# A change to a kernel

A Trainium2 kernel in raw Bass. Each change is traced through the code before it is run; then its result is given, and at the end why.

## The inputs

From the reference program:

~~~python
kernel_name = 'mk_vit_tower_cls_d1_tok_img256_r4_722f26'
~~~

The reference program's inputs, by name, type and shape:

~~~text
x: float32 [4, 64, 128, 64]
cls_tok: float32 [1, 1, 64]
L0_tok_W: float32 [64, 1152]
L0_attn_Wq: float32 [64, 64]
L0_attn_bq: float32 [64]
L0_attn_Wk: float32 [64, 64]
L0_attn_bk: float32 [64]
L0_attn_Wv: float32 [64, 64]
L0_attn_bv: float32 [64]
L0_attn_beta: float32 [2]
L0_ffn_Wg: float32 [64, 8]
L0_ffn_bg: float32 [8]
L0_ffn_W1: float32 [8, 64, 256]
L0_ffn_b1: float32 [8, 256]
L0_ffn_W2: float32 [8, 256, 64]
L0_ffn_b2: float32 [8, 64]
~~~

## The kernel

This version passes the check below. Parts that the changes do not touch are left out, as marked.

~~~python
from contextlib import ExitStack
import numpy as np
import concourse.bass as bass
from concourse import mybir
F32 = mybir.dt.float32
F16 = mybir.dt.float16
ALU = mybir.AluOpType
ACT = mybir.ActivationFunctionType
AX_X = mybir.AxisListType.X
B, C, T, V = 4, 64, 128, 64
PATCH, STRIDE = 16, 8
NP = T // STRIDE
NBLK = NP + 1
NF = 2 * (PATCH // 2 + 1)
D = 64
SEQ = V * NP
TILES = SEQ // 128
# ... lines 18 to 32 left out
def build(nc, x, cls_tok, wf, wqk, wv, beta, wg, bg, w1, b1, w2, b2,
          dft, ident, qtab, ktab, negmask, before, sel, out):
    ctx = ExitStack()
    with ctx:
        def sb(name, shape, dt=F32):
            return ctx.enter_context(nc.sbuf_tensor(name, shape, dt))
        def sem(name):
            return ctx.enter_context(nc.semaphore(name))
        xs = sb("xs", [128, B * XB])
        def later(first, n):
            assert first + n <= B * XB
            return xs[:, first:first + n]
        AD, AE = ALL * D, ALL * E * E
        P32 = later(4 * SEQ, 2 * SEQ).rearrange("p (r n) -> p r n", r=2)
        Phi, Plo = (later(2 * SEQ * k, 2 * SEQ).bitcast(F16).rearrange("p (r n) -> p r n", r=4) for k in range(2))
        hid_first = later(0, 4 * SEQ).rearrange("p (r n) -> p r n", r=4)
        wspread = later(4 * SEQ, 2 * SEQ).rearrange("p (r n) -> p r n", r=2)
        own = 6 * SEQ
        diff = later(own + AD, AE).rearrange("p (t e f) -> p t e f", e=E, f=E)
        equal = later(own + AD + AE, AE).rearrange("p (t e f) -> p t e f", e=E, f=E)
        wcur = later(own + AD + 2 * AE, AD // 2).bitcast(F16).rearrange("p (t g e) -> p t g e", g=2, e=32)
# ... lines 54 to 60 stand in the diff
        dft_sb = sb("dft_sb", [OG * NF, OG * PATCH])
        G = sb("G", [128, 4, 2, 64])
        parts = sb("parts", [128, SEQ])
        FH = parts[:, :].bitcast(F16)
        fold = sb("fold", [128, D])
        fold16 = sb("fold16", [128, D], F16)
        wp_sb = sb("wp_sb", [128, 3 * D])
        WPh = sb("WPh", [128, 3 * D], F16)
        WPl = sb("WPl", [128, 3 * D], F16)
        bp_sb = sb("bp_sb", [128, 3 * D])
        bias16 = sb("bias16", [128, 3 * D], F16)
        ones16 = sb("ones16", [128, 512], F16)
        h_tok = sb("h_tok", [128, B * TILES + 1, D])
        centred = sb("centred", [128, TILES + 1, D])
        squares = sb("squares", [128, TILES + 1, D])
        n32 = sb("n32", [128, TILES + 1, D])
        nt16 = sb("nt16", [128, TILES + 1, 2 * D], F16)
        stats = sb("stats", [128, 5, TILES + 1])
# ... lines 79 to 136 left out
        ps = ctx.enter_context(nc.psum_tensor("ps", [128, 8, 512], F32))
        def banks(first, count=1):
            return ps[:, first:first + count, :].rearrange("p b n -> p (b n)")
# ... lines 140 to 166 left out
        tok_done = sem("tok_done")
        tok_copied = sem("tok_copied")
        n1_squared = sem("n1_squared")
        n1_sumsq = sem("n1_sumsq")
        n1_var = sem("n1_var")
        n1_rstd = sem("n1_rstd")
        n1_scaled = sem("n1_scaled")
        n1_hi = sem("n1_hi")
        n1_lo = sem("n1_lo")
        cls_hi = sem("cls_hi")
        cls_lo = sem("cls_lo")
        proj_w_hi = sem("proj_w_hi")
# ... lines 179 to 185 stand in the diff
        ln_sumsq = sem("ln_sumsq")
        ln_var = sem("ln_var")
        ln_rstd = sem("ln_rstd")
        ln_done = sem("ln_done")
        norm_T = sem("norm_T")
        xT_copied = sem("xT_copied")
        qk_done = sem("qk_done")
# ... lines 193 to 199 stand in the diff
        k_hi = sem("k_hi")
        k_lo = sem("k_lo")
        v_done = sem("v_done")
        v_lo = sem("v_lo")
        side_full = [sem("side_full0"), sem("side_full1")]
        side_free = [sem("side_free0"), sem("side_free1")]
        m_ready = sem("m_ready")
        mcls_max = sem("mcls_max")
        first_full = sem("first_full")
        first_free = sem("first_free")
        mcls_ready = sem("mcls_ready")
        score_done = sem("score_done")
# ... lines 212 to 324 left out
                engine.dma_start(to[:, FIRST:NP, :], src[:, FIRST:NP, :]).then_inc(x_landed[b], 16)
            else:
                engine.dma_start(to[:, 0:NP, :], src).then_inc(x_landed[b], 16)
        def blocks_of(b):
            return xs[:, b * XB:(b + 1) * XB].rearrange("p (j q v) -> p j q v", q=4, v=V)
        def last_step(b):
            return blocks_of(b)[64:128, NP - 1, 3:4, :].broadcast_to([64, 4, V])
        def norm_banks(k):
            return banks(6 if k == B else 4, 2)
        def value_bank(b):
            return {B - 2: 2, B - 1: 6}.get(b, 4)
        def row_of(b, k):
# ... lines 337 to 344 stand in the diff
            return 2 * (t % 4) + t // 4
        def first_pair(i):
            return 2 if i in (1, 3, 6) else 6
        block = ctx.enter_context(nc.Block())
        @block.sync
        def _(sp):
            sp.dma_start(wf_sb[:, :, :], wf.rearrange("p (r n) -> p r n", n=128)).then_inc(emb_w_landed, 16)
            load_half(sp, 0, 0)
            for g in range(2):
                sp.dma_start(wp_sb[64 * g:64 * g + 64, 0:2 * D], wqk[0:D, :]).then_inc(proj_w_landed, 16)
                sp.dma_start(wp_sb[64 * g:64 * g + 64, 2 * D:3 * D], wv[0:D, :]).then_inc(proj_w_landed, 16)
            sp.wait_ge(bias_cleared, 1)
# ... lines 357 to 385 left out
            with sp.Fori(0, B - 1) as b:
                sp.wait_ge(tokens_done, b + 1)
                sp.dma_start(out[bass.ds(b, 1), 1:SEQ + 1, :].rearrange("a (i p) d -> p (a i) d", p=128),
                             h_tok[:, bass.ds(b * TILES, TILES), :]).then_inc(stored, 16)
            for k in range(2):
                sp.wait_ge(tokens_done, B + k)
                sp.dma_start(out[B - 1, 1 + 512 * k:513 + 512 * k, :].rearrange("(i p) d -> p i d", p=128),
                             h_tok[:, (B - 1) * TILES + 4 * k:(B - 1) * TILES + 4 * k + 4, :]).then_inc(stored, 16)
            sp.wait_ge(stored, 16 * (B + 2))
        @block.scalar
        def _(act):
# ... lines 397 to 400 left out
            act.dma_start(h_tok[0:CROWS, B * TILES, :], cls_tok[0].broadcast_to([CROWS, D])).then_inc(cls_landed, 16)
            act.dma_start(qtab_sb[96:128, :], qtab).then_inc(aug_landed, 16)
            act.dma_start(qcol[96:128, 0:1], beta).then_inc(aug_landed, 16)
            act.dma_start(qcol[96:128, 1:2], negmask).then_inc(aug_landed, 16)
            load_half(act, 1, 1)
            act.wait_ge(emb_w_summed, 1)
            for o, m, summed in G_PARTS:
                nc.scalar.activation(G[64:128, :, :, o:o + m], summed(1), ACT.Copy).then_inc(emb_w_ready, 1)
            def square(k, rows, tiles):
                act.wait_ge(ln_centred, k + 1)
                nc.scalar.activation(squares[0:rows, 0:tiles, :], centred[0:rows, 0:tiles, :], ACT.Square, scale=D ** -0.5).then_inc(ln_squared, 1)
            def copy_parts(b):
                act.wait_ge(emb_done, b + 1)
# ... lines 414 to 427 stand in the diff
            def take_transposed(k, n):
                act.wait_ge(norm_T, k + 1)
                nc.scalar.activation(xT[:, 0:n], norm_banks(k)[:, 0:n], ACT.Copy).then_inc(xT_copied, 1)
            def project_queries_hi(k, cols, n):
                act.wait_ge(qk_done, k + 1)
                nc.scalar.activation(QB[0:64, cols], banks(6, 2)[0:64, 0:n], ACT.Copy, scale=QSCALE / WSCALE).then_inc(q_hi, 1)
            def project_keys_hi(k, cols, n):
                act.wait_ge(qk_done, k + 1)
                nc.scalar.activation(KB[64:128, cols], banks(6, 2)[64:128, 0:n], ACT.Copy, scale=1 / WSCALE).then_inc(k_hi, 1)
            def project_hi(k, cols, n):
                project_queries_hi(k, cols, n)
                project_keys_hi(k, cols, n)
            def last_columns(h):
                return slice((B - 1) * SEQ + 512 * h, (B - 1) * SEQ + 512 * h + 512)
            def project_last_hi(h):
                act.wait_ge(qk_done, B + 1 + h)
                nc.scalar.activation(QB[0:64, last_columns(h)], ps[0:64, 6 + h, :], ACT.Copy, scale=QSCALE / WSCALE).then_inc(q_hi, 1)
                nc.scalar.activation(KB[64:128, last_columns(h)], ps[64:128, 6 + h, :], ACT.Copy, scale=1 / WSCALE).then_inc(k_hi, 1)
            def project_hi_again(k, cols):
                act.wait_ge(q_hi, k + 1)
                nc.scalar.activation(QA[0:64, cols], QB[0:64, cols], ACT.Copy).then_inc(hi_again, 1)
                act.wait_ge(k_hi, k + 1)
                nc.scalar.activation(KA[0:64, cols], KB[64:128, cols], ACT.Copy).then_inc(hi_again, 1)
            def values_hi(b):
                act.wait_ge(v_done, b + 2)
                nc.scalar.activation(Vh[:, b * TILES:(b + 1) * TILES, 0:D], ps[:, value_bank(b), :].rearrange("p (t d) -> p t d", d=D),
                                     ACT.Copy, scale=1 / WSCALE).then_inc(v_hi, 1)
# ... lines 455 to 459 left out
            nc.scalar.activation(WPh[:, :], wp_sb[:, :], ACT.Copy, scale=WSCALE).then_inc(proj_w_hi, 1)
            nc.scalar.activation(bias16[:, :], bp_sb[:, :], ACT.Copy, scale=WSCALE).then_inc(proj_w_hi, 1)
# ... lines 462 to 465 left out
            nc.scalar.activation(Vc[:, 0:D], ps[0:CROWS, 4, 0:D], ACT.Copy, scale=1 / WSCALE).then_inc(v_hi, 1)
            copy_parts(0)
            load_half(act, 3, 1)
            square_first(0)
            take_tokens(0)
            split_high(0)
            def split_weights():
                act.wait_ge(ffn_w_landed, 96)
                nc.scalar.activation(WA[:, :], w1f[:, 0:E * H], ACT.Copy, scale=WSCALE).then_inc(w1_hi, 1)
                act.wait_ge(gate_w_landed, 64)
                nc.scalar.activation(GA[:, :], wgf[:, :], ACT.Copy, scale=WSCALE).then_inc(w1_hi, 1)
                act.wait_ge(b2_landed, 64)
                nc.scalar.activation(B2A[:, :, :], b2f[:, :, :], ACT.Copy).then_inc(b2_hi, 1)
            for b in range(1, B - 1):
# ... lines 480 to 483 left out
                square_first(b)
# ... lines 485 to 490 left out
            def row_of_maxima(b):
                for k in range(2):
                    act.wait_ge(side_full[k], side(b, "row", k))
                    row, bank = row_of(b, k)
                    nc.scalar.activation(QA[64:65, b * SEQ + 512 * k:b * SEQ + 512 * k + 512], ps[row:row + 1, bank, :],
                                         ACT.Copy).then_inc(side_free[k], 1)
# ... lines 497 to 499 left out
            def exponentials(b):
                for t in range(TILES):
                    act.wait_ge(score_done, b * TILES + t + 1)
                    act.wait_ge(hi_used, b * TILES + t + 1)
                    nc.scalar.activation(Phi[:, t % PART_RING, :], banks(2 * (t % 2), 2), ACT.Exp).then_inc(phi_done, 1)
                    if b == 0 and t == 0:
                        project_keys_hi(B - 1, batch_cols(B - 2), SEQ)
                    elif b == 0 and t == TILES - 2:
                        split_high(B - 1)
                    elif b == B - 1 and t == 3:
                        square(N2, 128, TILES)
                    elif b == B - 1 and t == TILES - 2:
                        class_exponentials()
                    elif b == B - 1 and t == TILES - 1:
                        take_norm(0)
                    if b * TILES + t >= P_RING:
                        act.wait_ge(*low_of(*divmod(b * TILES + t - P_RING, TILES)))
                    nc.scalar.activation(P32[:, t % P_RING, :], banks(2 * (t % 2), 2), ACT.Exp).then_inc(exp_done, 1)
# ... lines 518 to 524 stand in the diff
                        project_last_hi(0)
                        project_last_hi(1)
                    if t == TILES - 2 and b < B - 1:
                        row_of_maxima(b + 1)
                        class_key(b + 1)
                    if b == B - 2 and t == TILES - 1:
                        values_hi(B - 1)
            def class_exponentials():
                act.wait_ge(consts_set, 5)
                act.wait_ge(cq_scored, 1)
                nc.scalar.activation(Pz32[:, :], ps[:, 6, 0:B * TILES], ACT.Exp).then_inc(cq_exp, 1)
                nc.scalar.activation(diagonal(Pzh), ps[:, 6, 0:B * TILES].rearrange("p (b t) -> p b t", b=B), ACT.Exp).then_inc(cq_exp, 1)
                nc.scalar.activation(Pzc[:, :], ps[0:1, 6, B * TILES:B * TILES + B], ACT.Exp).then_inc(cq_exp, 1)
            def take_norm(c):
                act.wait_ge(n2_T, c + 1)
                nc.scalar.activation(FA[:, tokens_of(c)], banks(6, 2)[:, 0:128 * tile_count(c)], ACT.Copy).then_inc(f_hi, 1)
            def take_weights(c):
                act.wait_ge(w1_lo, 4)
                act.wait_ge(wT_done, c + 1)
                nc.scalar.activation(weights_of(c), ps[:, 6, :] if c < B else ps[0:64, 6, 0:B], ACT.Copy).then_inc(wT_copied, 1)
# ... lines 545 to 547 left out
            def copy_spread(b, p):
# ... lines 549 to 551 left out
                nc.scalar.activation(wspread[:, p % 2, :], banks(6, 2), ACT.Copy).then_inc(spread_copied, 1)
# ... lines 553 to 558 left out
            def gelu(b, x):
# ... lines 560 to 564 left out
                nc.scalar.activation(hid(x), banks(2 * (x % 2), 2), ACT.Gelu,
                                     bias=b1_sb[:, n:n + 1], scale=1.0 / WSCALE).then_inc(gelu_done, 1)
# ... lines 567 to 602 left out
            act.wait_ge(ocls_step, 4)
            act.dma_start(out[:, 0, :], h_tok[0:B, B * TILES, :]).then_inc(stored, 16)
        @block.vector
        def _(dve):
            nc.vector.memset(h_tok[:, B * TILES, :], 0.0).then_inc(clstok_cleared, 1)
            nc.vector.memset(b2f[:, :, :], 0.0).then_inc(b2_cleared, 1)
            nc.vector.memset(QA[64:96, :], 0.0).then_inc(ones_set, 1)
            nc.vector.memset(Vh[:, :, D:D + 1], 1.0).then_inc(ones_set, 1)
            nc.vector.memset(Vl[:, :, D:D + 1], 0.0).then_inc(ones_set, 1)
            nc.vector.memset(Vc[:, D:D + 1], 1.0).then_inc(ones_set, 1)
            dve.wait_ge(ident_landed, 16)
            nc.vector.tensor_copy(ident16[:, :], ic[:, 0:128]).then_inc(ident16_set, 1)
            nc.vector.tensor_tensor(fold[:, :], ic[:, 0:D], ic[:, D:2 * D], ALU.add).then_inc(ident16_set, 1)
# ... lines 616 to 624 stand in the diff
            def pad(b):
                dve.wait_ge(x_landed[b], 32)
                for h in range(2):
                    nc.vector.tensor_copy(blocks_of(b)[64 * h:64 * h + 64, NP, :, :], last_step(b)).then_inc(padded, 1)
            def spread(a, shape):
                return a.unsqueeze(2).broadcast_to(shape)
            def norm_centre(k, src, rows, tiles):
                r, s = slice(0, rows), slice(0, tiles)
                nc.vector.tensor_reduce(stats[r, 0, s], src, AX_X, ALU.add).then_inc(ln_sum, 1)
                dve.wait_ge(ln_sum, k + 1)
                nc.vector.scalar_tensor_tensor(centred[r, s, :], spread(stats[r, 0, s], [rows, tiles, D]), -1.0 / D, src,
                                               ALU.mult, ALU.add).then_inc(ln_centred, 1)
            def norm_variance(k, rows, tiles):
                r, s = slice(0, rows), slice(0, tiles)
                dve.wait_ge(ln_squared, k + 1)
                nc.vector.tensor_reduce(stats[r, 2, s], squares[r, s, :], AX_X, ALU.add).then_inc(ln_sumsq, 1)
            def norm_scale(k, rows, tiles, to):
                r, s = slice(0, rows), slice(0, tiles)
                dve.wait_ge(ln_rstd, k + 1)
                nc.vector.tensor_tensor(to, centred[r, s, :], spread(stats[r, 4, s], [rows, tiles, D]), ALU.mult).then_inc(ln_done, 1)
            dve.wait_ge(cls_landed, 16)
            norm_centre(0, h_tok[0:CROWS, B * TILES:ALL, :], CROWS, 1)
            norm_variance(0, CROWS, 1)
            norm_scale(0, CROWS, 1, n32[0:CROWS, 0:1, :])
            dve.wait_ge(ln_done, 1)
            nc.vector.tensor_copy(nt16[0:CROWS, 0, 0:D], n32[0:CROWS, 0, :]).then_inc(cls_hi, 1)
            dve.wait_ge(cls_hi, 1)
            nc.vector.tensor_tensor(nt16[0:CROWS, 0, D:2 * D], n32[0:CROWS, 0, :], nt16[0:CROWS, 0, 0:D], ALU.subtract).then_inc(cls_lo, 1)
            pad(0)
            dve.wait_ge(proj_w_hi, 2)
            nc.vector.scalar_tensor_tensor(WPl[:, :], wp_sb[:, :], WSCALE, WPh[:, :], ALU.mult, ALU.subtract).then_inc(proj_w_lo, 1)
            nc.vector.scalar_tensor_tensor(bias16[32:64, :], bp_sb[32:64, :], WSCALE, bias16[32:64, :], ALU.mult, ALU.subtract).then_inc(proj_w_lo, 1)
            dve.wait_ge(aug_landed, 48)
            nc.vector.tensor_scalar(qtab_sb[96:128, :], qtab_sb[96:128, :], qcol[96:128, 0:1], None, ALU.mult).then_inc(qaug_scaled, 1)
# ... lines 659 to 661 left out
            nc.vector.scalar_tensor_tensor(QA[96:128, 0:SEQ], qhi[96:128, 0:SEQ], qcol[96:128, 1:2],
                                           qtab_sb[96:128, 0:SEQ], ALU.mult, ALU.add).then_inc(qaug_ready, 1)
            nc.vector.scalar_tensor_tensor(QA[96:128, CLS:COLS], qhi[96:128, SEQ:SEQ + B], qcol[96:128, 1:2],
                                           qtab_sb[96:128, SEQ:SEQ + B], ALU.mult, ALU.add).then_inc(qaug_ready, 1)
# ... lines 666 to 673 left out
            def project_queries_low(k, cols, n):
                dve.wait_ge(q_hi, k + 1)
                nc.vector.scalar_tensor_tensor(QB[64:128, cols], banks(6, 2)[0:64, 0:n], QSCALE / WSCALE, QB[0:64, cols],
                                               ALU.mult, ALU.subtract).then_inc(q_lo, 1)
            def project_keys_low(k, cols, n):
                dve.wait_ge(k_hi, k + 1)
                nc.vector.scalar_tensor_tensor(KB[0:64, cols], banks(6, 2)[64:128, 0:n], 1 / WSCALE, KB[64:128, cols],
                                               ALU.mult, ALU.subtract).then_inc(k_lo, 1)
# ... lines 682 to 684 left out
            def project_last_low(h):
                cols = slice((B - 1) * SEQ + 512 * h, (B - 1) * SEQ + 512 * h + 512)
                dve.wait_ge(q_hi, B + 1 + h)
                nc.vector.scalar_tensor_tensor(QB[64:128, cols], ps[0:64, 6 + h, :], QSCALE / WSCALE, QB[0:64, cols],
                                               ALU.mult, ALU.subtract).then_inc(q_lo, 1)
                dve.wait_ge(k_hi, B + 1 + h)
                nc.vector.scalar_tensor_tensor(KB[0:64, cols], ps[64:128, 6 + h, :], 1 / WSCALE, KB[64:128, cols],
                                               ALU.mult, ALU.subtract).then_inc(k_lo, 1)
            def third_values_hi():
                dve.wait_ge(v_done, B)
                nc.vector.tensor_scalar(Vh[:, (B - 2) * TILES:(B - 1) * TILES, 0:D], ps[:, value_bank(B - 2), :].rearrange("p (t d) -> p t d", d=D),
                                        1 / WSCALE, None, ALU.mult).then_inc(v_hi_third, 1)
            def values_low(b):
                if b == B - 2:
                    dve.wait_ge(v_hi_third, 1)
                else:
                    dve.wait_ge(v_hi, b + 2 if b < B - 2 else b + 1)
                tiles = slice(b * TILES, (b + 1) * TILES)
                nc.vector.scalar_tensor_tensor(Vl[:, tiles, 0:D], ps[:, value_bank(b), :].rearrange("p (t d) -> p t d", d=D), 1 / WSCALE,
                                               Vh[:, tiles, 0:D], ALU.mult, ALU.subtract).then_inc(v_lo, 1)
# ... lines 705 to 720 stand in the diff
                dve.wait_ge(n1_hi, b + 1)
                nc.vector.tensor_tensor(nt16[:, 0:TILES, D:2 * D], n32[:, 0:TILES, :], nt16[:, 0:TILES, 0:D], ALU.subtract).then_inc(n1_lo, 1)
            def first_class_scores():
                dve.wait_ge(first_full, 1)
                nc.vector.tensor_copy(mpart[:, :, 2], ps[:, 1, 0:TILES]).then_inc(mcls_max, 1)
                nc.vector.tensor_copy(mcls[:, 2:3], ps[:, 1, TILES:TILES + 1]).then_inc(first_free, 1)
            def first_maxima(i):
                dve.wait_ge(first_full, 2 + i)
                pair = first_pair(i)
# ... lines 730 to 743 stand in the diff
            split_low(1)
            for i in range(1, 4):
# ... lines 746 to 753 stand in the diff
            split_low(2)
            for i in range(6, TILES):
                first_maxima(i)
            def class_key(b):
                dve.wait_ge(side_full[0], side(b, "class", 0))
                dve.wait_ge(ckey_less, b)
                nc.vector.tensor_copy(mpart[:, :, 2], ps[:, 6, 0:TILES]).then_inc(side_free[0], 1)
            def class_key_rows(b):
                dve.wait_ge(side_full[0], side(b, "key", 0) + (b == B - 1))
                if b:
                    dve.wait_ge(hi_used, PART_RING + (b - 1) * TILES + CLASS_AT[b - 1] + 2)
                nc.vector.tensor_copy(ckeyT[:, :], ps[0:CROWS, 6, 0:128]).then_inc(side_free[0], 1)
# ... lines 766 to 770 left out
            def all_maxima(b):
# ... lines 772 to 779 left out
                nc.vector.tensor_tensor(ckey[:, 0, :], mpart[:, :, 2], mneg[:, :], ALU.add).then_inc(ckey_less, 1)
# ... lines 781 to 793 left out
            def normalise(b):
# ... lines 795 to 798 left out
                for i in range(TILES):
                    tokens = h_tok[:, b * TILES + i, :]
                    last = nc.vector.scalar_tensor_tensor(tokens, sums[:, i // 4, i % 4, 0:D], rden[:, i:i + 1], tokens, ALU.mult, ALU.add)
                last.then_inc(acc_free, 1)
            def second_centre(c, tiles=TILES):
                dve.wait_ge(acc_free, c + 2)
                norm_centre(N2 + c, h_tok[:, c * TILES:c * TILES + tiles, :], 128, tiles)
            def second_scale(c, tiles=TILES):
                norm_scale(N2 + c, 128, tiles, n32[:, 0:tiles, :])
# ... lines 808 to 810 left out
                nc.vector.tensor_copy(nt16[:, 0:tiles, 0:D], n32[:, 0:tiles, :]).then_inc(n2_hi, 1)
                dve.wait_ge(n2_hi, c + 1)
                nc.vector.tensor_tensor(nt16[:, 0:tiles, D:2 * D], n32[:, 0:tiles, :], nt16[:, 0:tiles, 0:D], ALU.subtract).then_inc(n2_lo, 1)
# ... lines 814 to 819 left out
            def gate_ranks(q):
# ... lines 821 to 825 left out
                step(q, 1, nc.vector.scalar_tensor_tensor(lg, ps[:, gate_bank(q), 0:E * n].rearrange("p (t e) -> p t e", e=E), 1.0 / WSCALE,
                                                          bg_sb[:, :].unsqueeze(1).broadcast_to([128, n, E]), ALU.mult, ALU.add))
# ... lines 828 to 831 left out
                step(q, 5, nc.vector.scalar_tensor_tensor(flat(equal), flat(diff), 0.0, before_sb[:, :].unsqueeze(1).broadcast_to([128, n, E * E]),
                                                          ALU.is_equal, ALU.mult))
                step(q, 6, nc.vector.scalar_tensor_tensor(flat(diff), flat(diff), 0.0, flat(equal), ALU.is_gt, ALU.add))
                step(q, 7, nc.vector.tensor_reduce(rank[:, s, :], diff[:, s, :, :], AX_X, ALU.add))
                step(q, 8, nc.vector.scalar_tensor_tensor(expd[:, s, :], rank[:, s, :], 1.0, chosen[:, s, :], ALU.is_equal, ALU.mult))
                step(q, 9, nc.vector.tensor_reduce(csum[:, 0, s], expd[:, s, :], AX_X, ALU.add))
            def gate_weights(q):
# ... lines 839 to 841 left out
                step(q, 10, nc.vector.scalar_tensor_tensor(expd[:, s, :], rank[:, s, :], 1.0, csum[:, 1, s].unsqueeze(2).broadcast_to([128, n, E]),
                                                           ALU.is_equal, ALU.mult))
                step(q, 11, nc.vector.scalar_tensor_tensor(chosen[:, s, :], rank[:, s, :], 0.0, expd[:, s, :], ALU.is_equal, ALU.add))
                step(q, 12, nc.vector.tensor_scalar(csum[:, 0, s], csum[:, 1, s], 1.0, None, ALU.add))
                step(q, 13, nc.vector.reciprocal(csum[:, 2, s], csum[:, 0, s]))
                step(q, 14, nc.vector.tensor_tensor(weights[:, s, :], chosen[:, s, :], csum[:, 2, s].unsqueeze(2).broadcast_to([128, n, E]), ALU.mult))
# ... lines 848 to 852 left out
                dve.wait_ge(exp_done, b * TILES + t + 1 + SCORE_RING)
                dve.wait_ge(lo_used, b * TILES + t + 1)
                nc.vector.tensor_tensor(Plo[:, t % PART_RING, :], P32[:, t % P_RING, :], Phi[:, t % PART_RING, :],
                                        ALU.subtract).then_inc(plo_vector, 1)
            def low_parts(b, first, last):
                for t in range(first, last):
                    if (b, t) in LOW_ON_VECTOR:
                        low_part(b, t)
            dve.sem_inc(acc_free, 1)
            all_maxima(0)
            third_values_hi()
            values_low(2)
# ... lines 865 to 871 stand in the diff
            for b in range(B - 1):
                if b:
                    normalise(b - 1)
                if b == 1:
                    project_last_low(0)
                    project_last_low(1)
                tile_maxima(b + 1, 1, 2)
# ... lines 879 to 885 stand in the diff
                all_maxima(b + 1)
                if b == 0:
                    split_low(3)
                if b + 2 < B:
                    class_key(b + 2)
                    tile_maxima(b + 2, 0, 1)
                if b < B - 2:
                    low_parts(b, TILES - 1, TILES)
                split_class_key(b + 1)
                if b == B - 2:
                    low_parts(b, TILES - 1, TILES)
            values_low(3)
# ... lines 898 to 912 left out
            mine = h_tok[0:B, B * TILES, :]
# ... lines 914 to 916 left out
            nc.vector.scalar_tensor_tensor(mine, ps[0:B, 7, 0:D], rcls[:, :], mine, ALU.mult, ALU.add).then_inc(cq_added, 1)
# ... lines 918 to 924 left out
            def add_tokens(b):
                tokens = h_tok[:, b * TILES:(b + 1) * TILES, :]
                dve.wait_ge(fold_done, b + 1)
                nc.vector.tensor_tensor(tokens, ps[:, 6, :].rearrange("p (t d) -> p t d", d=D), tokens, ALU.add).then_inc(tokens_done, 1)
            def class_bias():
                dve.wait_ge(hcls_done, 1)
                nc.vector.scalar_tensor_tensor(hcls[:, :, :], ps[:, 7, 0:HT * B].rearrange("p (n c) -> p n c", c=B), 1.0 / WSCALE,
                                               b1_sb[:, :].unsqueeze(2).broadcast_to([128, HT, B]), ALU.mult, ALU.add).then_inc(hcls_biased, 1)
            def class_token():
                dve.wait_ge(ocls_done, 1)
                nc.vector.tensor_tensor(ocls[:, :, :], ps[0:B, 7, :].rearrange("p (e d) -> p e d", d=D),
                                        weights[0:B, B * TILES, :].unsqueeze(2).broadcast_to([B, E, D]), ALU.mult).then_inc(ocls_step, 1)
                nc.vector.tensor_tensor(mine, ps[0:B, 6, 0:D], mine, ALU.add).then_inc(ocls_step, 1)
                dve.wait_ge(ocls_step, 2)
                nc.vector.tensor_reduce(scls[:, :], ocls[:, :, :].rearrange("p e d -> p d e"), AX_X, ALU.add).then_inc(ocls_step, 1)
                dve.wait_ge(ocls_step, 3)
                nc.vector.tensor_tensor(mine, mine, scls[:, :], ALU.add).then_inc(ocls_step, 1)
            def term(b, p):
# ... lines 943 to 950 left out
                for k in range(2):
                    part = slice(512 * k, 512 * k + 512)
                    nc.vector.tensor_tensor((eterm if p else esum)[:, part], ps[:, 4 + k, :], wspread[:, p % 2, part], ALU.mult).then_inc(term_ready, 1)
# ... lines 954 to 1007 left out
            for k in range(2):
                part = slice(512 * k, 512 * k + 512)
                nc.vector.tensor_tensor(eterm[:, part], ps[:, 4 + k, :], wspread[:, p % 2, part], ALU.mult).then_inc(term_ready, 1)
                dve.wait_ge(term_ready, 2 * B * PAIRS - 1 + k)
                nc.vector.tensor_tensor(esum[:, part], esum[:, part], eterm[:, part], ALU.add).then_inc(sum_ready, 1)
            for k in range(2):
                tokens = h_tok[:, (B - 1) * TILES + 4 * k:(B - 1) * TILES + 4 * k + 4, :]
                dve.wait_ge(fold_done, B + k)
                nc.vector.tensor_tensor(tokens, ps[:, 6 + k, 256 * k:256 * k + 256].rearrange("p (t d) -> p t d", d=D), tokens,
                                        ALU.add).then_inc(tokens_done, 1)
        @block.gpsimd
        def _(pool):
# ... lines 1020 to 1026 left out
            def rstd(k, rows, tiles):
                pool.wait_ge(ln_sumsq, k + 1)
                r, s = slice(0, rows), slice(0, tiles)
                nc.gpsimd.tensor_tensor(stats[r, 3, s], stats[r, 2, s], epsilon[r, s], ALU.add).then_inc(ln_var, 1)
                pool.wait_ge(ln_var, k + 1)
                nc.gpsimd.tensor_tensor(stats[r, 4, s], stats[r, 3, s], minus_half[r, s], ALU.pow).then_inc(ln_rstd, 1)
            pool.wait_ge(consts_set, 5)
            rstd(0, CROWS, 1)
            def first_rstd(b):
                pool.wait_ge(n1_sumsq, b + 1)
                nc.gpsimd.tensor_tensor(stats[:, 3, 0:TILES], stats[:, 2, 0:TILES], epsilon[:, 0:TILES], ALU.add).then_inc(n1_var, 1)
                pool.wait_ge(n1_var, b + 1)
                nc.gpsimd.tensor_tensor(stats[:, 4, 0:TILES], stats[:, 3, 0:TILES], minus_half[:, 0:TILES], ALU.pow).then_inc(n1_rstd, 1)
# ... lines 1040 to 1044 left out
            nc.gpsimd.tensor_tensor(own_hi[:, :], ident16[0:CROWS, 0:TILES], ident16[0:CROWS, 2 * TILES:CROWS], ALU.add).then_inc(vc_own, 1)
# ... lines 1046 to 1049 left out
            nc.gpsimd.tensor_tensor(vsel[:, :, :], own_hi[:, :].unsqueeze(2).broadcast_to(by_tile),
                                    vch[:, :].unsqueeze(1).broadcast_to(by_tile), ALU.mult).then_inc(vc_spread, 1)
            pool.wait_ge(vc_lo, 1)
            nc.gpsimd.tensor_tensor(vsel_lo[:, :, :], ident16[0:CROWS, TILES:2 * TILES].unsqueeze(2).broadcast_to(by_tile),
                                    vcl[:, :].unsqueeze(1).broadcast_to(by_tile), ALU.mult).then_inc(vc_spread, 1)
            pool.wait_ge(vc_spread, 2)
            nc.gpsimd.tensor_tensor(vsel[:, :, :], vsel[:, :, :], vsel_lo[:, :, :], ALU.add).then_inc(vc_ready, 1)
# ... lines 1057 to 1059 left out
            for k in range(0, E * H, 512):
                part = slice(k, k + 512)
                nc.gpsimd.tensor_scalar(w1f[:, part], w1f[:, part], WSCALE, None, ALU.mult).then_inc(w1_scaled, 1)
# ... lines 1063 to 1066 left out
            def split_gate_weights():
                pool.wait_ge(w1_hi, 2)
                nc.gpsimd.tensor_scalar(wgf[:, :], wgf[:, :], WSCALE, None, ALU.mult).then_inc(gate_w_scaled, 1)
# ... lines 1070 to 1092 left out
            pool.wait_ge(n1_scaled, B)
# ... lines 1094 to 1100 left out
            rstd(N2, 128, TILES)
            low_parts(B - 1, 3, TILES)
            gate_power(0)
            rstd(N2 + 1, 128, TILES)
            def add_term(b, p):
                pool.wait_ge(term_ready, 2 * (b * PAIRS + p + 1))
                nc.gpsimd.tensor_tensor(esum, esum, eterm, ALU.add).then_inc(sum_ready, 1)
            rstd(N2 + 2, 128, TILES)
# ... lines 1109 to 1111 left out
            for b in range(1, B):
                add_term(b - 1, PAIRS - 1)
                gate_power(b + 1)
                if b == 1:
                    rstd(N2 + 3, 128, TILES + 1)
# ... lines 1117 to 1119 left out
        def _(pe):
# ... lines 1121 to 1134 left out
                    pe.wait_ge(x0_first, 32)
                    for i in range(8):
                        embed_step(0, i, 0, NP // 2)
                pe.wait_ge(x_landed[b], 32)
                for i in range(8):
                    if i == 4:
                        pe.wait_ge(padded, 2 * b + 2)
                    for work in at.get(i, ()):
                        work()
                    last = embed_step(b, i, *((NP // 2, NP // 2) if b == 0 else ()))
                last.then_inc(emb_done, 1)
            def sum_halves(b):
                pe.wait_ge(parts_copied, b + 1)
# ... lines 1148 to 1157 stand in the diff
                if k == B:
                    pe.wait_ge(n1_lo, k)
                    for h in range(2):
                        pe.wait_ge(side_free[h], side(2, 0, h))
                elif k:
                    pe.wait_ge(n1_lo, k)
                    pe.wait_ge(v_hi, k)
                    pe.wait_ge(v_lo, k - 1)
                else:
                    pe.wait_ge(cls_lo, 1)
                for i in range(tiles):
                    last = nc.tensor.matmul(norm_banks(k)[:, 128 * i:128 * i + rows], nt16[0:rows, at_half(i), :], ident16[0:rows, 0:rows], start=True, stop=True)
# ... lines 1170 to 1206 left out
                    nc.tensor.matmul(ps[32 * b:32 * b + 1, 1, TILES:TILES + 1], QA[:, CLS:CLS + 1], KA[:, CLS:CLS + 1], start=True, stop=True)
                class_key_scores(0, 1).then_inc(first_full, 1)
            def class_key_scores(b, bank):
                for i in range(TILES):
                    for g, (KX, QX) in enumerate(((KA, QA), (KB, QB))):
                        last = nc.tensor.matmul(ps[:, bank, i:i + 1], QX[:, b * SEQ + 128 * i:b * SEQ + 128 * i + 128], KX[:, CLS:CLS + 1],
                                                start=(g == 0), stop=(g == 1))
                return last
            def first_scores_of_tile(i):
                pair = first_pair(i)
                before = max([j for j in range(i) if first_pair(j) == pair], default=None)
                if i == 0:
# ... lines 1219 to 1231 stand in the diff
                for k in range(2):
                    ins = nc.tensor.matmul(ps[:, pair + k, :], QA[:, 128 * i:128 * i + 128], KA[:, 512 * k:512 * k + 512], start=True, stop=True)
                ins.then_inc(first_full, 1)
            def tile(i):
                return lambda: first_scores_of_tile(i)
            pe.wait_ge(emb_w_ready, 6)
            pe.wait_ge(ident_landed, 16)
            pe.wait_ge(ident16_set, 3)
            pe.wait_ge(ones_set, 5)
            def class_projections():
                pe.wait_ge(proj_w_lo, 2)
# ... lines 1243 to 1249 stand in the diff
            sum_halves(1)
            embed(2, {3: [first_class_scores, tile(0)], 5: [tile(1)], 6: [tile(2)], 7: [lambda: transposed(2, TILES, 128), tile(3)]})
            pe.wait_ge(first_free, 4)
            project_queries_keys(2, SEQ)
            project_values(2, TILES, 128)
            pe.wait_ge(first_free, 5)
            sum_halves(2)
            embed(3, {2: [tile(4)], 4: [tile(5)], 5: [tile(6)], 6: [tile(7)], 7: [lambda: transposed(3, TILES, 128)]})
            def cols(b, t, n):
                return bass.ds(b * SEQ + t, n)
            def own(b, turn, bank):
                before_it = side(b, turn, bank) - 1
# ... lines 1262 to 1290 left out
                for g, (KX, QX) in enumerate(((KA, QA), (KB, QB))):
                    for k in range(2):
                        last = nc.tensor.matmul(ps[:, pair + k, :], KX[:, cols(b, 128 * t, 128)], QX[:, cols(b, 512 * k, 512)],
                                                start=(g == 0), stop=(g == 1))
                    if g == 0:
                        for h in between:
                            tile_turn(b + 1, h)
                last.then_inc(score_done, 1)
            def sum_tile(i):
                return ps[:, 4 + i // 4, (D + 1) * (i % 4):(D + 1) * (i % 4 + 1)]
            def values_high(b, t):
                pe.wait_ge(phi_done, b * TILES + t + 1)
# ... lines 1303 to 1309 stand in the diff
                                                start=(t == 0 and i % 4 == 0 and g == 0), stop=False, skip_group_check=True)
                last.then_inc(hi_used, 1)
            def values_low(b, t):
                pe.wait_ge(*low_of(b, t))
                for i in range(TILES):
                    last = nc.tensor.matmul(sum_tile(i), Plo[:, t % PART_RING, 128 * i:128 * i + 128], Vh[:, bass.ds(b * TILES + t, 1), :],
                                            start=False, stop=(t == TILES - 1), skip_group_check=True)
                last.then_inc(lo_used, 1)
            def class_values(b):
                pe.wait_ge(side_free[0], side(b, "key", 0))
                pe.wait_ge(vc_ready, 1)
                for i in range(TILES):
# ... lines 1322 to 1326 left out
            def attend(b):
                more = b < B - 1
                for t in range(TILES):
# ... lines 1330 to 1349 left out
                    if b == 1 and t == 1:
                        values_low(b, 0)
# ... lines 1352 to 1376 left out
                    if t > 0 and not (b == 1 and t == 1):
                        values_low(b, t - 1)
# ... lines 1379 to 1392 left out
                values_low(b, TILES - 1)
            def transposed_norm(c):
                pe.wait_ge(n2_lo, min(c, B - 1) + 1)
                for i in range(tile_count(c)):
                    last = nc.tensor.matmul(banks(6, 2)[:, 128 * i:128 * i + 128], nt16[:, i if c < B else TILES, :], ident16[:, :], start=True, stop=True)
# ... lines 1398 to 1637 left out
    before = (np.arange(E)[None, :] < np.arange(E)[:, None]).astype(np.float32).reshape(1, E * E)
# ... lines 1639 to 1644 left out
def kernel(x, cls_tok, L0_tok_W, L0_attn_Wq, L0_attn_bq, L0_attn_Wk, L0_attn_bk, L0_attn_Wv, L0_attn_bv, L0_attn_beta,
# ... lines 1646 to 1669 left out
    aps = {k: nc.dram_tensor(f"{k}_dram", v.shape, mybir.dt.from_np(v.dtype), kind="ExternalInput").ap() for k, v in arrays.items()}
    out = nc.dram_tensor("out_dram", (B, SEQ + 1, D), F32, kind="ExternalOutput").ap()
# ... lines 1672 to 1674 left out
~~~

## The check

Each version is built for the chip and then run in the instruction-level simulator with its race detector on. The run must end, and the outputs must be finite and agree with the reference within bounds. A version can fail by a data race, a semaphore race, a deadlock, NaN or inf, wrong values, a read of memory that it has not written, or a refusal by the build. The simulator fills memory that was never written with NaN and refuses most reads of bytes that still belong to an earlier tile.

## Change 1, to the kernel above

~~~diff
--- before.py
+++ after.py
@@ -54,7 +54,7 @@
         esum = later(own + 2 * AD + 2 * AE, SEQ)
         eterm = later(own + 2 * AD + 2 * AE + SEQ, SEQ)
         esplit = eterm.bitcast(F16).rearrange("p (g n) -> p g n", g=2)
-        ic = sb("ic", [128, 2 * 128])
+        ic = sb("ic", [128, 128 + 2])
         ident32 = ic[:, 0:128]
         ident16 = sb("ident16", [128, 128], F16)
         wf_sb = sb("wf_sb", [OG * NF, OGROUPS, 128])
@@ -179,7 +179,6 @@
         proj_w_lo = sem("proj_w_lo")
         bias_cleared = sem("bias_cleared")
         centring_set = sem("centring_set")
-        centring_ready = sem("centring_ready")
         ln_sum = sem("ln_sum")
         ln_centred = sem("ln_centred")
         ln_squared = sem("ln_squared")
@@ -193,7 +192,8 @@
         hi_again = sem("hi_again")
         hi_first = sem("hi_first")
         hi_moved = [sem(f"hi_moved{b}") for b in range(1, B)]
-        last_centred = sem("last_centred")
+        n1_mean = sem("n1_mean")
+        n1_centred = sem("n1_centred")
         v_hi_third = sem("v_hi_third")
         q_hi = sem("q_hi")
         q_lo = sem("q_lo")
@@ -337,8 +337,12 @@
             return (64, 6 + k) if b else (64 * k, 0)
         def parts_of(b):
             return parts[:, 512 * (b % 2):512 * (b % 2) + 512]
-        def summed_tokens(b, kind):
-            return banks(4 if b == B - 1 else 2, 2).rearrange("p (j s h d) -> p s j h d", j=4, s=2, h=2)[:, kind]
+        def token_banks(b):
+            return banks(4 if b == B - 1 else 2, 2).rearrange("p (j x) -> p j x", j=4)
+        def summed_tokens(b):
+            return token_banks(b)[:, :, 0:128].rearrange("p j (h d) -> p j h d", h=2)
+        def summed_means(b):
+            return token_banks(b)[:, :, 128:130]
         def by_half(tiles):
             return tiles.rearrange("p (j h) d -> p j h d", h=2)
         def at_half(t):
@@ -414,14 +418,11 @@
                 by_token = parts_of(b).rearrange("p (v n) -> p n v", n=NP)
                 nc.scalar.activation(by_token, ps[:, b % 2, :].rearrange("p (n v) -> p n v", n=NP), ACT.Copy).then_inc(parts_copied, 1)
             def square_first(b):
-                act.wait_ge(tok_done, b + 1)
-                nc.scalar.activation(by_half(squares[:, 0:TILES, :]), summed_tokens(b, 1), ACT.Square, scale=D ** -0.5).then_inc(n1_squared, 1)
-            def square_last():
-                act.wait_ge(last_centred, 1)
+                act.wait_ge(n1_centred, b + 1)
                 nc.scalar.activation(squares[:, 0:TILES, :], centred[:, 0:TILES, :], ACT.Square, scale=D ** -0.5).then_inc(n1_squared, 1)
             def take_tokens(b):
-                act.wait_ge(tok_done, b + 1)
-                nc.scalar.activation(h_tok[:, b * TILES:(b + 1) * TILES, :].rearrange("p (h j) d -> p j h d", h=2), summed_tokens(b, 0), ACT.Copy).then_inc(tok_copied, 1)
+                act.wait_ge(*((n1_centred, b + 1) if b < B - 1 else (tok_done, B)))
+                nc.scalar.activation(h_tok[:, b * TILES:(b + 1) * TILES, :].rearrange("p (h j) d -> p j h d", h=2), summed_tokens(b), ACT.Copy).then_inc(tok_copied, 1)
             def split_high(b):
                 act.wait_ge(n1_scaled, b + 1)
                 nc.scalar.activation(nt16[:, 0:TILES, 0:D], n32[:, 0:TILES, :], ACT.Copy).then_inc(n1_hi, 1)
@@ -518,7 +519,7 @@
                     if b == 0 and t == 0:
                         take_tokens(B - 1)
                     elif b == 0 and t == 1:
-                        square_last()
+                        square_first(B - 1)
                     elif b == 1 and t == 0:
                         take_transposed(B, SEQ)
                     elif b == 1 and t == 1:
@@ -616,9 +617,7 @@
             nc.vector.tensor_tensor(fold16[:, :], ic[:, 0:D], ic[:, D:2 * D], ALU.add).then_inc(ident16_set, 1)
             for a in range(2):
                 for g in range(2):
-                    nc.vector.memset(ic[64 * a:64 * a + 64, 128 + 64 * g:192 + 64 * g], -1.0 / D if a == g else 0.0).then_inc(centring_set, 1)
-            dve.wait_ge(centring_set, 4)
-            nc.vector.tensor_tensor(ic[:, 128:256], ic[:, 128:256], ic[:, 0:128], ALU.add).then_inc(centring_ready, 1)
+                    nc.vector.memset(ic[64 * a:64 * a + 64, 128 + g:129 + g], -1.0 / D if a == g else 0.0).then_inc(centring_set, 1)
             dve.wait_ge(emb_w_summed, 1)
             for o, m, summed in G_PARTS:
                 nc.vector.tensor_copy(G[0:64, :, :, o:o + m], summed(0)).then_inc(emb_w_ready, 1)
@@ -705,16 +704,16 @@
             def sum_squares(b):
                 dve.wait_ge(n1_squared, b + 1)
                 nc.vector.tensor_reduce(stats[:, 2, 0:TILES], squares[:, 0:TILES, :], AX_X, ALU.add).then_inc(n1_sumsq, 1)
+            def centre_first(b):
+                dve.wait_ge(*((tok_done, b + 1) if b < B - 1 else (tok_copied, B)))
+                nc.vector.tensor_copy(stats[:, 0, 0:TILES].rearrange("p (j h) -> p j h", h=2), summed_means(b)).then_inc(n1_mean, 1)
+                dve.wait_ge(n1_mean, b + 1)
+                if b:
+                    dve.wait_ge(n1_scaled, b)
+                nc.vector.tensor_tensor(by_half(centred[:, 0:TILES, :]), summed_tokens(b), by_half(spread(stats[:, 0, 0:TILES], [128, TILES, D])),
+                                        ALU.add).then_inc(n1_centred, 1)
             def scale_first(b):
                 dve.wait_ge(n1_rstd, b + 1)
-                dve.wait_ge(tok_copied, b + 1)
-                rstd = by_half(spread(stats[:, 4, 0:TILES], [128, TILES, D]))
-                nc.vector.tensor_tensor(by_half(n32[:, 0:TILES, :]), summed_tokens(b, 1), rstd, ALU.mult).then_inc(n1_scaled, 1)
-            def centre_last():
-                dve.wait_ge(tok_copied, B)
-                nc.vector.tensor_copy(by_half(centred[:, 0:TILES, :]), summed_tokens(B - 1, 1)).then_inc(last_centred, 1)
-            def scale_last():
-                dve.wait_ge(n1_rstd, B)
                 nc.vector.tensor_tensor(n32[:, 0:TILES, :], centred[:, 0:TILES, :], spread(stats[:, 4, 0:TILES], [128, TILES, D]),
                                         ALU.mult).then_inc(n1_scaled, 1)
             def split_low(b):
@@ -730,14 +729,16 @@
                 nc.vector.tensor_reduce(mpart[:, i, 0:2], ps[:, pair:pair + 2, :], AX_X, ALU.max).then_inc(first_free, 1)
             project_low(0, slice(CLS, COLS), B)
             pad(1)
+            centre_first(0)
             sum_squares(0)
             scale_first(0)
             split_low(0)
             pad(2)
             first_hi_again()
             project_low(1, slice(0, SEQ), SEQ)
+            centre_first(1)
+            values_low(0)
             sum_squares(1)
-            values_low(0)
             first_class_scores()
             scale_first(1)
             first_maxima(0)
@@ -746,8 +747,9 @@
                 first_maxima(i)
             pad(3)
             project_low(2, slice(SEQ, 2 * SEQ), SEQ)
+            centre_first(2)
+            values_low(1)
             sum_squares(2)
-            values_low(1)
             first_maxima(4)
             scale_first(2)
             first_maxima(5)
@@ -865,7 +867,7 @@
             project_queries_low(3, slice(2 * SEQ, 3 * SEQ), SEQ)
             split_class_key(0)
             project_keys_low(3, slice(2 * SEQ, 3 * SEQ), SEQ)
-            centre_last()
+            centre_first(B - 1)
             class_key(1)
             tile_maxima(1, 0, 1)
             sum_squares(3)
@@ -879,7 +881,7 @@
                 class_key_rows(b)
                 if b == 0:
                     tile_maxima(1, 2, 4)
-                    scale_last()
+                    scale_first(B - 1)
                     tile_maxima(1, 4, TILES)
                 else:
                     tile_maxima(b + 1, 2, TILES)
@@ -1148,10 +1150,9 @@
                 if b == B - 1:
                     pe.wait_ge(xT_copied, B)
                 elif b:
-                    pe.wait_ge(n1_scaled, b)
                     pe.wait_ge(tok_copied, b)
                 for j in range(4):
-                    last = nc.tensor.matmul(ps[:, (4 if b == B - 1 else 2) + j // 2, 256 * (j % 2):256 * (j % 2) + 256], parts_of(b)[:, 128 * j:128 * j + 128], ic[:, :],
+                    last = nc.tensor.matmul(ps[:, (4 if b == B - 1 else 2) + j // 2, 256 * (j % 2):256 * (j % 2) + 130], parts_of(b)[:, 128 * j:128 * j + 128], ic[:, :],
                                             start=True, stop=True)
                 last.then_inc(tok_done, 1)
             def transposed(k, tiles, rows):
@@ -1219,13 +1220,11 @@
                     pe.wait_ge(q_lo, 2)
                     pe.wait_ge(k_lo, 2)
                 elif i == 1:
-                    pe.wait_ge(n1_scaled, 2)
                     pe.wait_ge(tok_copied, 2)
                 elif i == 4:
                     pe.wait_ge(q_lo, 3)
                     pe.wait_ge(k_lo, 3)
                 elif i == 6:
-                    pe.wait_ge(n1_scaled, 3)
                     pe.wait_ge(tok_copied, 3)
                 else:
                     pe.wait_ge(first_free, before + 2)
@@ -1243,7 +1242,7 @@
                 project_queries_keys(0, B)
                 project_values(0, 1, CROWS)
             embed(0, {3: [lambda: transposed(0, 1, CROWS)], 6: [class_projections]})
-            pe.wait_ge(centring_ready, 1)
+            pe.wait_ge(centring_set, 4)
             embed(1, {1: [lambda: sum_halves(0)], 7: [lambda: transposed(1, TILES, 128)]})
             project_queries_keys(1, SEQ)
             project_values(1, TILES, 128)
@@ -1303,7 +1302,7 @@
                 if t == 0:
                     pe.wait_ge(acc_free, b + 1)
                     pe.wait_ge(v_lo, b + 1)
-                    pe.wait_ge(last_centred, 1)
+                    pe.wait_ge(n1_centred, B)
                 for i in range(TILES):
                     for g, VX in enumerate((Vh, Vl)):
                         last = nc.tensor.matmul(sum_tile(i), Phi[:, t % PART_RING, 128 * i:128 * i + 128], VX[:, bass.ds(b * TILES + t, 1), :],
~~~

### Trace

1. The diff, hunk by hunk.
- `ic` shrinks from 256 to 130 columns.
- `centring_ready` and `last_centred` go; `n1_mean` and `n1_centred` arrive.
- `summed_tokens` and the new `summed_means` view two PSUM banks as 4 groups of 256 words, taking words 0:128 and 128:130.
- Scalar: `square_first` reads `centred`; `take_tokens` waits `n1_centred`, or `tok_done` for the last batch; `square_last` becomes `square_first(B - 1)`.
- Vector: four [64,1] memsets; `centre_first` added; `scale_first` reads `centred`; `values_low(0)` and `values_low(1)` move ahead of `sum_squares`.
- Tensor: `n1_scaled` waits removed in three places, matmuls 130 wide, waits on `centring_set` 4 and on `n1_centred` B.

2. Who writes the two new columns? Columns 128 and 129 are each written by two memsets of 64 partitions, -1/64 where `a == g`, else 0. The four fill all 128 rows of both. PE waits `centring_set` 4, which is every increment, and `ident_landed` 16 for the identity. With `parts` as the stationary operand, column 128+g sums partitions 64g..64g+63 times -1/64, the negative mean of half g. Adding is therefore the right sign. The identity DMA line is left out; the printed `ident32`, `fold` and `ident16` lines all stay within columns 0:128. The removed in-place add had no other printed consumer.

3. Shapes and banks. Each matmul starts at 256*(j%2) and writes 130 words, ending at 130 or 386, inside one 512-word bank. `summed_tokens` is [128,4,2,64] with strides 256, 64, 1, the same pattern the old `scale_first` gave `tensor_tensor`. The mean operand is `stats` with strides 2, 1, 0, as the old rstd operand was. `stats[:, 0, 0:TILES]` as (j h) and `by_half(centred)` both use index 2j+h, so mean and token agree. One PSUM input per Vector instruction keeps to the Trainium skill's PSUM page; the outputs are in SBUF.

4. Vector hazards inside `centre_first`. The copy to `stats[:,0]` is awaited through `n1_mean` b+1 before its use, so the read-after-write is closed. Is the row overwritten early at b=1? The previous reader increments `n1_centred` 1; Scalar's square waits for that, and `sum_squares(0)` waits `n1_squared` 1, so the reader is done. For the class token, `norm_variance` waits `ln_squared`, which follows `ln_centred`.

5. Is `centred` overwritten while read? At b=1 the wait is `n1_scaled` 1, from `scale_first(0)`, already issued. At b=2 it is 2 and at b=3 it is 3, each issued earlier in Vector's program. `n1_scaled` b follows rstd, sumsq and the square, so Scalar's read is finished too. At b=0 the class-token readers are closed by `ln_squared` 1 and `ln_done` 1. `squares` follows the same chain: `n1_centred` b+1 comes after `n1_scaled` b, hence after `n1_sumsq` b, and the square overwrites nothing live.

6. PSUM banks 2 and 3 for b=0..2. Vector reads them in two instructions, waited on `tok_done` b+1; Scalar copies after `n1_centred` b+1, issued in order behind the means copy, which `n1_mean` proves complete. Could PE overwrite early now that `n1_scaled` is not awaited? `scale_first` no longer touches PSUM, and `tok_copied` implies `n1_centred`. `sum_halves(1)` waits `tok_copied` 1; `tile(1)` waits 2; `tile(6)` waits 3. `sum_halves(2)` also stands behind `first_free` 5, the class scores plus tiles 0..3. No bank overlap is left.

7. Banks 4 and 5 for b=3 reverse the order: Scalar waits `tok_done` 4 and copies, Vector waits `tok_copied` 4 and centres. PE's `values_high` with t=0 waits `n1_centred` 4 before writing `sum_tile` in banks 4 and 5. That is the completion of the last reader, replacing `last_centred`.

8. Can Scalar and Vector wait in a ring? b=0: Scalar issues `copy_parts(0)`, then `square_first(0)` waits `n1_centred` 1; Vector needs `tok_done` 1, which needs `parts_copied` 1 and centring. Before it come `project_low(0)` and `pad(1)`, whose class projections and x loads stand earlier. Then `scale_first(0)` feeds `split_high(0)`. This runs through.

9. b=1: Vector's `project_low(1)` waits `q_hi` and `k_hi` 2 before `centre_first(1)`, so Scalar must issue those before `square_first(1)`. Lines 480 to 483, in front of `square_first(b)`, are left out, as are 485 to 490. What the printed part shows is that PE does `project_queries_keys(1)` before `sum_halves(1)`, so transposes and parts must be taken before the square anyway; the projection's own place is not printed. `values_low(0)` now precedes `sum_squares(1)`: it waits `v_hi` 2, and if `values_hi(0)` stands after the square, the square is released by `centre_first(1)`, already issued. The move thus loosens nothing harmful: the old order also had it before `scale_first(1)`.

10. b=2: `pad(3)` and `project_low(2)` precede `centre_first(2)`, the latter with the same left-out lines. `sum_halves(2)` needs `first_free` 5, issued earlier by Vector. `tile(4)` needs `q_lo` and `k_lo` 3, satisfied; `tile(6)` needs `tok_copied` 3, reachable once Scalar passes `n1_centred` 3. b=3: Scalar in the first exponentials issues `project_keys_hi(B - 1, batch_cols(B - 2), SEQ)` after t=0's Phi, then `take_tokens(3)`; Vector's low parts and `centre_first(3)` follow; at t=1 the square waits `n1_centred` 4, reachable without any later Scalar instruction. PE's `hi_used` waits follow that too.

11. Removed transitive orders. `parts` slot reuse: `copy_parts(2)` overwrites what `sum_halves(0)` read; Scalar passed `n1_centred` 1, behind `tok_done` 1. `n32` overwrite at b: `split_low(b-1)` waited `n1_hi` b, and its own read is covered by Vector's waits on `n1_mean` b+1 in `centre_first` and on `n1_rstd` b+1, which follow increments of later Vector instructions. `stats[:,2]` and `stats[:,4]` still follow the `n1_sumsq`/`n1_rstd` chain. Each new semaphore has one incrementing engine, in order.

12. Weighing. Every printed hazard closes, and the arithmetic is the same mean subtraction. The riskiest new access is Vector's centring read of banks 4 and 5, closed by `pe.wait_ge(n1_centred, B)` and the `tok_copied` B wait. The residual risk is a ring through the unprinted place of Scalar's projections before `square_first(b)`. The forecast is a pass.

Verdict before the run: it passes the check (chance of passing: 85 in 100).

### Result

The version passed the check.

## Why change 1 passed

A near version failed with a data race:

~~~text
PsumBankConflict: PSUM bank conflict (core 0): PE WRITE(ps) and the earlier Activation READ(ps) both use PSUM bank 4, partitions 0-31, and nothing orders them: the earlier instruction is Activation instruction #56 and engine PE is only synchronized with Activation instructions through #55.
Prior Instruction I-230 : ACT Activation wait:S[n1_centred]>=4 out=[dt.float32@h_tok_set+1536:[[2112, 128], [64, 4], [256, 2], [1, 64]]] in=[dt.float32@ps_set+2048:[[4096, 128], [256, 4], [1, 128]], 0, 1, 0] func=ActivationFunctionType.Copy  update:S[tok_copied]++1
[cut]
~~~

From that version to this one:

~~~diff
--- before.py
+++ after.py
@@ -422,5 +422,5 @@
                 nc.scalar.activation(squares[:, 0:TILES, :], centred[:, 0:TILES, :], ACT.Square, scale=D ** -0.5).then_inc(n1_squared, 1)
             def take_tokens(b):
-                act.wait_ge(n1_centred, b + 1)
+                act.wait_ge(*((n1_centred, b + 1) if b < B - 1 else (tok_done, B)))
                 nc.scalar.activation(h_tok[:, b * TILES:(b + 1) * TILES, :].rearrange("p (h j) d -> p j h d", h=2), summed_tokens(b), ACT.Copy).then_inc(tok_copied, 1)
             def split_high(b):
@@ -706,6 +706,6 @@
                 nc.vector.tensor_reduce(stats[:, 2, 0:TILES], squares[:, 0:TILES, :], AX_X, ALU.add).then_inc(n1_sumsq, 1)
             def centre_first(b):
-                dve.wait_ge(tok_done, b + 1)
-                nc.vector.tensor_copy(stats[:, 0, 0:TILES].rearrange("p (h j) -> p j h", h=2), summed_means(b)).then_inc(n1_mean, 1)
+                dve.wait_ge(*((tok_done, b + 1) if b < B - 1 else (tok_copied, B)))
+                nc.vector.tensor_copy(stats[:, 0, 0:TILES].rearrange("p (j h) -> p j h", h=2), summed_means(b)).then_inc(n1_mean, 1)
                 dve.wait_ge(n1_mean, b + 1)
                 if b:
~~~

The likeliest place to break is PSUM banks 4 and 5 for the last batch. `sum_halves(3)` fills them, Scalar and Vector both read them, and `values_high` then writes `sum_tile` there, guarded at t=0 by `pe.wait_ge(n1_centred, B)`. That single wait must cover both readers.

It does, because the order is a chain. Scalar's copy waits `tok_done` 4 and increments `tok_copied`. Vector's `centre_first(3)` waits `tok_copied` 4, reads the means and then the tokens, and increments `n1_centred`. The fourth `n1_centred` therefore implies that Scalar's copy is complete.

In the near version Vector waited `tok_done` and Scalar waited `n1_centred`, so Scalar read after the very event PE waited for. The message shows it: the copy with `wait:S[n1_centred]>=4`, Activation instruction #56, against a PE write in bank 4, with PE synchronized only through #55. The writer is cut off and is likely `values_high`. The third line of the repair, the means' `rearrange` from `(h j)` to `(j h)`, orders nothing: it pairs each mean with its own token, a separate fault of values that this message does not report.

The rule, from the message and the Trainium skill's PSUM page, is that two engines must not touch one bank and 32-partition quadrant unordered.

In batches 0 to 2 Scalar goes last and PE waits `tok_copied`, which covers `n1_centred`.

The trace in hindsight. Step 7 decided it: it found that the last batch reverses the reader order and that `n1_centred` 4 therefore marks the last reader. The near version's run confirms exactly that dependence.

Step 10 has one phrase that the printed code does not support, "PE's `hi_used` waits": the printed `hi_used` waits are Scalar's in `exponentials` and Vector's in `class_key_rows`, while PE increments it in `values_high`. Nothing in the verdict hung on it.

Steps 9 and 10 rested partly on left-out Scalar lines in front of `square_first(b)`, and step 2 on the left-out identity load. The pass settles both doubts for the simulator: no ring, and no unwritten read. A run on the chip: not run.

To carry over. When two engines read a PSUM bank and a third waits on only one of them before overwriting it, check that the awaited reader itself waited for the other reader's completion. Recheck this whenever a change reorders the readers or swaps the awaited semaphore.
